# A change to a kernel

A Trainium2 kernel in raw Bass. Each change is traced through the code before it is run; then its result is given, and at the end why.

## The inputs

From the reference program:

~~~python
kernel_name = 'mk_hybrid_d1_jaxref_r8_c53c1b'
~~~

The reference program's inputs, by name, type and shape:

~~~text
L0_attn_a_input_tensor: float32 [8, 256, 128]
L0_attn_a_qkv_weight: float32 [384, 128]
L0_attn_a_qkv_bias: float32 [384]
L0_attn_a_out_weight: float32 [128, 128]
L0_attn_a_out_bias: float32 [128]
L0_attn_b_Wkqv: float32 [16, 128, 264]
L0_attn_b_bkqv: float32 [16, 264]
L0_attn_b_Wp: float32 [128, 128]
L0_attn_b_bp: float32 [128]
L0_ffn_router_w: float32 [8, 128]
L0_ffn_router_b: float32 [8]
L0_ffn_gate_w: float32 [8, 512, 128]
L0_ffn_up_w: float32 [8, 512, 128]
L0_ffn_down_w: float32 [8, 128, 512]
~~~

## The kernel

This version passes the check below. Parts that the changes do not touch are left out, as marked.

~~~python
from contextlib import ExitStack
import concourse.bass as bass
from concourse import mybir
ALU = mybir.AluOpType
ACT = mybir.ActivationFunctionType
AX_X = mybir.AxisListType.X
F32 = mybir.dt.float32
F32R = mybir.dt.float32r
BF16 = mybir.dt.bfloat16
I32 = mybir.dt.int32
# ... lines 11 to 17 stand in the diff
QUAD = 32
VCOLS = 16
# ... lines 20 to 55 stand in the diff
        def _(act):
            if "scalar_first" in work:
                work["scalar_first"](act)
            act.wait_ge(std_in, 1)
            act.activation(rstd, rstd, ACT.Sqrt).then_inc(std_out, 1)
            if "scalar" in work:
                work["scalar"](act)
        for name in ("sync", "gpsimd", "tensor"):
            if name in work:
                {"sync": block.sync, "gpsimd": block.gpsimd, "tensor": block.tensor}[name](work[name])
def attention(nc, kept, causal, x_res, mean_var, rstd, stats, cst, ident, ident_bf, causal_bf, weights, split_w=None):
    scale = float((D if causal else DH) ** -0.5)
    UNITS = HEADS // 2 if causal else 4
    with ExitStack() as ctx:
        tag = "c" if causal else "a"
        def sb(name, shape, dt):
            return ctx.enter_context(nc.sbuf_tensor(f"{tag}_{name}", shape, dt))
        def sem(name):
            return kept.enter_context(nc.semaphore(f"{tag}_{name}"))
        WCOLS = HEADS * P if causal else 2 * GROUPS * 3 * QUAD
        w_hi = sb("w_hi", [P, WCOLS], F32R)
        w_lo = sb("w_lo", [P, WCOLS], F32R)
        V_COLS = P + HEADS if causal else P
# ... lines 79 to 84 left out
        loaded, hi_made = sem("loaded"), sem("hi_made")
        def load(sp):
            for dst, name in ((wv, "wv"), (wo, "wo"), (bv, "bv"), (bo, "bo")):
                sp.dma_start(dst[:, :], weights[name]).then_inc(loaded, 16)
        if causal:
            with (nc.sbuf_tensor("c_wqT", [P, HEADS, P], F32) as wqT, nc.sbuf_tensor("c_wkT", [P, HEADS, P], F32) as wkT,
                  nc.sbuf_tensor("c_bq", [P, HEADS], F32) as bq, nc.sbuf_tensor("c_bk", [P, HEADS], F32) as bk,
                  nc.sbuf_tensor("c_bqk", [P, HEADS], F32) as bqk,
                  nc.psum_tensor("c_ps_m", [P, HEADS * P], F32) as ps_m, nc.psum_tensor("c_ps_c", [P, 512], F32) as ps_c):
                bqk_made, w_made = sem("bqk_made"), sem("w_made")
                def load_all(sp):
                    load(sp)
                    for dst, name in ((wqT[:, :, :], "wqT"), (wkT[:, :, :], "wkT"), (bq[:, :], "bq"), (bk[:, :], "bk")):
                        sp.dma_start(dst, weights[name]).then_inc(loaded, 16)
# ... lines 99 to 145 left out
        TWO = range(2)
        xn = sb("xn", [P, CH, P], F32)
# ... lines 148 to 169 left out
        def bank(name, n=1):
# ... lines 171 to 174 left out
        ps_x = bank("ps_x")
        ps_p = [bank(f"ps_p{i}") for i in TWO]
        consts_set = sem("consts_set")
        xn_ready, xt_done, xhi_ready, xlo_ready = sem("xn_ready"), sem("xt_done"), sem("xhi_ready"), sem("xlo_ready")
# ... lines 179 to 229 left out
        with nc.Block() as block:
# ... lines 231 to 409 left out
            def _(pe):
# ... lines 411 to 499 left out
                def end(b, p, c, part, i):
                    n = CH * b + c
                    if part == 0:
                        pe.wait_ge(o_kept, GROUPS * (b + 1))
# ... lines 504 to 512 left out
                    elif part == 1:
                        pe.wait_ge(att_done, n + 1)
                        pe.transpose(ps_x[:, 0:P], att[:, :, :].rearrange("p h d -> p (h d)"), ident).then_inc(att_t_done, 1)
                    else:
                        pe.wait_ge(att_t_kept, n + 1)
                        pe.matmul(ps_x[:, 0:P], att_t[:, :], wo[:, :], start=True, stop=True).then_inc(out_done, 1)
# ... lines 519 to 538 stand in the diff
            left = rb("left", shape, F32)
            chosen = rb("chosen", [P, TOPK] + shape[1:], F32)
            both = rb("both", shape, BF16)
            key = rb("key", shape, F32)
            top = rb("top", [P, TOPK, TILES], F32)
            rank = rb("rank", [P, TOPK, TILES], F32)
# ... lines 545 to 551 stand in the diff
            end_tile = rb("end_tile", [P, EXPERTS], F32)
# ... lines 553 to 570 stand in the diff
                    def then(instruction):
# ... lines 572 to 584 stand in the diff
                    for k in range(TOPK):
                        then(dve.tensor_reduce(top[:, k, :], src[:, :, :], AX_X, ALU.max))
                        then(dve.tensor_tensor(key[:, :, :], src[:, :, :], wide(top[:, k, :]), ALU.is_equal))
# ... lines 588 to 590 left out
                        if k == 0:
                            then(dve.scalar_tensor_tensor(out=left[:, :, :].rearrange("p t e -> p (t e)"),
                                                          in0=chosen[:, 0, :, :].rearrange("p t e -> p (t e)"),
                                                          scalar=-3.0e38, in1=logits[:, :, :].rearrange("p t e -> p (t e)"),
                                                          op0=ALU.mult, op1=ALU.add))
# ... lines 596 to 626 stand in the diff
                        act.wait_ge(xt_done, q + 1)
                        act.copy(xt[:, q * TPB:(q + 1) * TPB, :], ps_t[q][:, :].rearrange("p (t k) -> p t k", k=P)
# ... lines 629 to 634 stand in the diff
                        pe.wait_ge(xn_ready, (q + 1) * TPB)
                        for t in range(TPB):
                            last = pe.transpose(ps_t[q][:, t * P:(t + 1) * P], xn[:, q * TPB + t, :], ident)
                        last.then_inc(xt_done, 1)
                    for t in range(TILES):
                        if t % TPB == 0:
                            pe.wait_ge(xt_kept, t // TPB + 1)
                        last = pe.matmul(ps_l[:, t * EXPERTS:(t + 1) * EXPERTS], xt[:, t, :], router_w[:, :],
# ... lines 643 to 821 stand in the diff
            return ctx.enter_context(nc.sbuf_tensor(name, shape, dt))
        def sem(name):
            return ctx.enter_context(nc.semaphore(name))
        x_res = sb("x_res", [P, TILES, P], F32)
        consts = sb("consts", [P, CONST_COLS], F32)
        mean_var = sb("mean_var", [P, TILES, 2], F32)
        stats = sb("stats", [P, TILES, 6], F32)
        rstd = sb("rstd", [P, TILES], F32)
        ones_bf, below_bf, ident_bf, causal_bf = (sb(n, [P, P], BF16) for n in ("ones_bf", "below_bf", "ident_bf", "causal_bf"))
        gate_w = [sb(f"gate_{n}", [P, EXPERTS, FF], F32R) for n in ("hi", "lo")]
        up_w = [sb(f"up_{n}", [P, EXPERTS, FF], F32R) for n in ("hi", "lo")]
# ... lines 833 to 846 stand in the diff
                    sp.dma_start(consts[:, :], ins["consts"]).then_inc(small, 16)
                    sp.dma_start(to_cast[:, :, :], ins["cast"]).then_inc(small, 16)
# ... lines 849 to 874 stand in the diff
            def _(sp):
                sp.dma_start(out.rearrange("(t p) d -> p t d", p=P), x_res[:, :, :]).then_inc(stored, 16)
# ... lines 877 to 898 stand in the diff
    from concourse.bass_utils import run_bass_kernel_spmd
    a = {k: np.asarray(v) for k, v in inputs.items()}
    wide = lambda v: np.ascontiguousarray(np.broadcast_to(v[None, :], (P, v.shape[0])))
    qkv, qkv_b = a["L0_attn_a_qkv_weight"], a["L0_attn_a_qkv_bias"]
    def groups(w):
        w = w.reshape(GROUPS, 1, QUAD, -1)
        return np.broadcast_to(w, (GROUPS, 3, QUAD, w.shape[-1])).reshape(GROUPS * 3 * QUAD, -1)
# ... lines 906 to 914 stand in the diff
        "gate_w": a["L0_ffn_gate_w"].transpose(2, 0, 1).reshape(P, -1),
        "up_w": a["L0_ffn_up_w"].transpose(2, 0, 1).reshape(P, -1),
# ... lines 917 to 928 left out
    ins = {k: nc.dram_tensor(f"in_{k}", v.shape, mybir.dt.from_np(v.dtype), kind="ExternalInput").ap()
# ... lines 930 to 934 left out
~~~

## The check

Each version is built for the chip and then run in the instruction-level simulator with its race detector on. The run must end, and the outputs must be finite and agree with the reference within bounds. A version can fail by a data race, a semaphore race, a deadlock, NaN or inf, wrong values, a read of memory that it has not written, or a refusal by the build. The simulator fills memory that was never written with NaN and refuses most reads of bytes that still belong to an earlier tile.

## Change 1, to the kernel above

~~~diff
--- before.py
+++ after.py
@@ -11,7 +11,8 @@
 U32 = mybir.dt.uint32
 P = 128
 BATCH, SEQ, D = 8, 256, 128
-TILES = BATCH * SEQ // P
+TOKENS = BATCH * SEQ
+TILES = TOKENS // P
 CH = SEQ // P
 HEADS, DH = 16, 8
 GROUPS = 4
@@ -20,36 +21,38 @@
 EXPERTS, TOPK, FF = 8, 2, 512
 FCH = FF // P
 SLOT_TILES = TILES * TOPK + EXPERTS
+RING = 4
 LN_EPS = 1e-5
 MASKED = -1.0e30
-_WIDTHS = dict(ident=P, ones=P, head=HEADS, group=GROUPS, rank=EXPERTS, full=TILES,
-               upto=EXPERTS * EXPERTS, tile_no=SLOT_TILES)
-CONST, _at = {}, 0
-for _name, _width in _WIDTHS.items():
-    CONST[_name] = (_at, _at + _width)
-    _at += _width
-CONST_COLS = _at
+def columns(widths):
+    at, where = 0, {}
+    for name, width in widths.items():
+        where[name] = (at, at + width)
+        at += width
+    return where, at
+CONST, CONST_COLS = columns(dict(ident=P, ones=P, head=HEADS, group=GROUPS))
+MOE_CONST, MOE_COLS = columns(dict(rank=EXPERTS, full=TILES, upto=EXPERTS * EXPERTS, tile_no=SLOT_TILES, row_no=P,
+                                   part_no=1, pair_no=TOPK * TILES, pad_row=SLOT_TILES))
 def behind(eng, sem, value):
     if isinstance(value, int) and value <= 0:
         return
     eng.wait_ge(sem, value)
 def layer_norm_stats(nc, sem, x_res, mean_var, stats, rstd, work):
-    moments, std_in, std_out, rstd_done = sem("moments"), sem("std_in"), sem("std_out"), sem("rstd_done")
-    stats_done = sem("stats_done")
+    moments, std_in, std_out = sem("moments"), sem("std_in"), sem("std_out")
     with nc.Block() as block:
         @block.vector
         def _(dve):
             if "vector_first" in work:
                 work["vector_first"](dve)
             for t in range(TILES):
-                dve.bn_stats(stats[:, t, :], x_res[:, t, :]).then_inc(stats_done, 1)
-            dve.wait_ge(stats_done, TILES)
+                dve.bn_stats(stats[:, t, :], x_res[:, t, :]).then_inc(moments, 1)
+            dve.wait_ge(moments, TILES)
             for t in range(TILES):
                 dve.bn_aggr(mean_var[:, t, :], stats[:, t, :]).then_inc(moments, 1)
-            dve.wait_ge(moments, TILES)
+            dve.wait_ge(moments, 2 * TILES)
             dve.tensor_scalar(rstd, mean_var[:, :, 1], LN_EPS, None, ALU.add).then_inc(std_in, 1)
             dve.wait_ge(std_out, 1)
-            dve.reciprocal(rstd, rstd).then_inc(rstd_done, 1)
+            dve.reciprocal(rstd, rstd)
             if "vector" in work:
                 work["vector"](dve)
         @block.scalar
@@ -519,20 +522,36 @@
                 pipeline(dict(norm=norm, v=v, project=project, spread_k=nothing, scores=scores, split=nothing,
                               shifted=shifted, values=values, end=end, shift=shift_), pe.Fori)
 def experts(nc, kept, layer, x_res, mean_var, rstd, stats, cst, ident, ones_bf, below_bf, gate_w, up_w, down_w, router_w,
-            router_b, slots_dram, y_dram, slots_zeroed):
+            router_b, moe_consts, xn_dram, y_dram, rings):
     with ExitStack() as ctx:
         def sb(name, shape, dt):
             return ctx.enter_context(nc.sbuf_tensor(f"m{layer}_{name}", shape, dt))
         def sem(name):
             return kept.enter_context(nc.semaphore(f"m{layer}_{name}"))
-        layer_norm_stats(nc, sem, x_res, mean_var, stats, rstd[:, :], {})
+        tables = sb("tables", [P, MOE_COLS], F32)
+        tables_in = sem("tables_in")
+        def load_tables(sp):
+            sp.dma_start(tables[:, :], moe_consts).then_inc(tables_in, 16)
+            sp.wait_ge(tables_in, 16)
+        layer_norm_stats(nc, sem, x_res, mean_var, stats, rstd[:, :], {"sync": load_tables})
+        def table(name):
+            return tables[:, MOE_CONST[name][0]:MOE_CONST[name][1]]
         gates = sb("gates", [P, TOPK, TILES], F32)
-        slot_u = sb("slot_u", [P, TOPK, TILES], U32)
         tile_expert = sb("tile_expert", [P, SLOT_TILES], I32)
+        src_row = sb("src_row", [P, SLOT_TILES], U32)
+        dst_row = sb("dst_row", [P, SLOT_TILES], U32)
+        xs = [sb(f"xs{j}", [P, P], F32) for j in range(RING)]
+        in_landed, out_landed, got, first_added, second_added = rings
+        BEFORE = 16 * layer * (SLOT_TILES // RING)
         shape = [P, TILES, EXPERTS]
+        def gather(pool, t):
+            pool.indirect_dma_start(out=xs[t % RING][:, :], out_offset=None, in_=xn_dram[:, :],
+                                    in_offset=bass.IndirectOffsetOnAxis(ap=src_row[:, t:t + 1], axis=0)
+                                    ).then_inc(in_landed[t % RING], 16)
         with ExitStack() as rctx:
             def rb(name, shape, dt):
                 return rctx.enter_context(nc.sbuf_tensor(f"m{layer}_{name}", shape, dt))
+            PAIRS = TOPK * TILES
             xn = rb("xn", [P, TILES, P], F32)
             xt = rb("xt", [P, TILES, P], F32)
             logits = rb("logits", shape, F32)
@@ -545,7 +564,6 @@
             drop = rb("drop", [P, TILES], F32)
             ex = rb("ex", [P, TILES], F32)
             den = rb("den", [P, TILES], F32)
-            total = rb("total", [P, EXPERTS], F32)
             over = rb("over", [P, EXPERTS, TILES], F32)
             n_tiles = rb("n_tiles", [P, EXPERTS], F32)
             upto = rb("upto", [P, EXPERTS, EXPERTS], F32)
@@ -553,18 +571,39 @@
             first_slot = rb("first_slot", [P, EXPERTS], F32)
             place = rb("place", shape, F32)
             placed = rb("placed", [P, TOPK] + shape[1:], F32)
-            slot_f = rb("slot_f", [P, TOPK, TILES], F32)
+            slot_f = rb("slot_f", [P, PAIRS], F32)
+            slot_i = rb("slot_i", [P, PAIRS], I32)
+            in_tile_i = rb("in_tile_i", [P, PAIRS], I32)
+            tile_i = rb("tile_i", [P, PAIRS], I32)
+            in_tile = rb("in_tile", [P, PAIRS], F32)
+            tile_of = rb("tile_of", [P, PAIRS], F32)
+            row_is = rb("row_is", [P, PAIRS, P], BF16)
+            tile_is = rb("tile_is", [P, PAIRS, SLOT_TILES], F32)
+            named = rb("named", [P, PAIRS, 2, SLOT_TILES], BF16)
+            found = rb("found", [P, SLOT_TILES], F32)
+            second = rb("second", [P, SLOT_TILES], F32)
+            padding = rb("padding", [P, SLOT_TILES], F32)
+            token = rb("token", [P, SLOT_TILES], F32)
             past = rb("past", [P, SLOT_TILES, EXPERTS], F32)
             te_f = rb("te_f", [P, SLOT_TILES], F32)
             ps_t = [rctx.enter_context(nc.psum_tensor(f"m{layer}_ps_t{i}", [P, 512], F32)) for i in range(4)]
             ps_l = rctx.enter_context(nc.psum_tensor(f"m{layer}_ps_l", [P, 512], F32))
             ps_n = rctx.enter_context(nc.psum_tensor(f"m{layer}_ps_n", [P, 512], F32))
             ps_c = rctx.enter_context(nc.psum_tensor(f"m{layer}_ps_c", [P, 512], F32))
+            ps_w = rctx.enter_context(nc.psum_tensor(f"m{layer}_ps_w", [P, 512], F32))
             xn_ready, xt_done, xt_kept, logits_done = sem("xn_ready"), sem("xt_done"), sem("xt_kept"), sem("logits_done")
             link, gap_ready, ex_done = sem("link"), sem("gap_ready"), sem("ex_done")
-            both_ready, counted, slots_ready, sent = sem("both_ready"), sem("counted"), sem("slots_ready"), sem("sent")
+            both_ready, counted, xn_written = sem("both_ready"), sem("counted"), sem("xn_written")
+            tiles_known, row_known, named_lo, named_hi, found_done, rows_ready = (
+                sem("tiles_known"), sem("row_known"), sem("named_lo"), sem("named_hi"), sem("found_done"), sem("rows_ready"))
             TPB = 4
             with nc.Block() as block:
+                @block.sync
+                def _(sp):
+                    for q in range(TILES // TPB):
+                        sp.wait_ge(xn_ready, (q + 1) * TPB)
+                        sp.dma_start(xn_dram[q * TPB * P:(q + 1) * TPB * P, :].rearrange("(t p) d -> p t d", p=P),
+                                     xn[:, q * TPB:(q + 1) * TPB, :]).then_inc(xn_written, 16)
                 @block.vector
                 def _(dve):
                     done = [0]
@@ -572,13 +611,13 @@
                         done[0] += 1
                         instruction.then_inc(link, 1)
                         dve.wait_ge(link, done[0])
-                    with dve.Fori(0, TILES) as t:
-                        dve.tensor_scalar(xn[:, t, :], x_res[:, t, :], mean_var[:, bass.ds(t, 1), 0],
-                                          rstd[:, bass.ds(t, 1)], ALU.subtract, ALU.mult).then_inc(xn_ready, 1)
+                    for t in range(TILES):
+                        dve.tensor_scalar(xn[:, t, :], x_res[:, t, :], mean_var[:, t, 0:1], rstd[:, t:t + 1],
+                                          ALU.subtract, ALU.mult).then_inc(xn_ready, 1)
                     dve.wait_ge(logits_done, 1)
                     wide = lambda a: a.unsqueeze(2).to_broadcast(shape)
                     rb_wide = router_b[:, :].unsqueeze(1).to_broadcast(shape)
-                    rank_wide = cst("rank").unsqueeze(1).to_broadcast(shape)
+                    rank_wide = table("rank").unsqueeze(1).to_broadcast(shape)
                     then(dve.tensor_tensor(logits[:, :, :], ps_l[:, 0:TILES * EXPERTS].rearrange("p (t e) -> p t e", e=EXPERTS),
                                            rb_wide, ALU.add))
                     src = logits
@@ -596,31 +635,53 @@
                             src = left
                     dve.tensor_tensor(both[:, :, :], chosen[:, 0, :, :], chosen[:, 1, :, :], ALU.add).then_inc(both_ready, 1)
                     dve.tensor_tensor(drop[:, :], top[:, 1, :], top[:, 0, :], ALU.subtract).then_inc(gap_ready, 1)
+                    dve.wait_ge(counted, 1)
+                    then(dve.tensor_tensor(over[:, :, :], ps_c[:, 0:EXPERTS].unsqueeze(2).to_broadcast([P, EXPERTS, TILES]),
+                                           table("full").unsqueeze(1).to_broadcast([P, EXPERTS, TILES]), ALU.is_gt))
+                    then(dve.tensor_reduce(n_tiles[:, :], over[:, :, :], AX_X, ALU.add))
+                    then(dve.tensor_tensor(upto[:, :, :], n_tiles[:, :].unsqueeze(1).to_broadcast([P, EXPERTS, EXPERTS]),
+                                           table("upto").rearrange("p (a b) -> p a b", b=EXPERTS), ALU.mult))
+                    then(dve.tensor_reduce(end_tile[:, :], upto[:, :, :], AX_X, ALU.add))
+                    then(dve.tensor_tensor(first_slot[:, :], end_tile[:, :], n_tiles[:, :], ALU.subtract))
+                    then(dve.tensor_scalar(first_slot[:, :], first_slot[:, :], float(P), None, ALU.mult))
+                    dve.wait_ge(counted, 2)
+                    then(dve.tensor_tensor(place[:, :, :], ps_n[:, 0:TILES * EXPERTS].rearrange("p (t e) -> p t e", e=EXPERTS),
+                                           first_slot[:, :].unsqueeze(1).to_broadcast(shape), ALU.add))
+                    then(dve.tensor_tensor(placed[:, :, :, :], chosen[:, :, :, :],
+                                           place[:, :, :].unsqueeze(1).to_broadcast([P, TOPK] + shape[1:]), ALU.mult))
+                    then(dve.tensor_reduce(slot_f[:, :], placed[:, :, :, :].rearrange("p k t e -> p (k t) e"), AX_X, ALU.add))
+                    then(dve.tensor_copy(slot_i[:, :], slot_f[:, :]))
+                    then(dve.tensor_scalar(tile_i[:, :], slot_i[:, :], P.bit_length() - 1, None, ALU.arith_shift_right))
+                    then(dve.tensor_scalar(in_tile_i[:, :], slot_i[:, :], P - 1, None, ALU.bitwise_and))
+                    then(dve.tensor_copy(tile_of[:, :], tile_i[:, :]))
+                    then(dve.tensor_copy(in_tile[:, :], in_tile_i[:, :]))
+                    dve.tensor_tensor(tile_is[:, :, :], tile_of[:, :].unsqueeze(2).to_broadcast([P, PAIRS, SLOT_TILES]),
+                                      table("tile_no").unsqueeze(1).to_broadcast([P, PAIRS, SLOT_TILES]), ALU.is_equal
+                                      ).then_inc(tiles_known, 1)
+                    for k in range(TOPK):
+                        half = slice(k * TILES, (k + 1) * TILES)
+                        dve.tensor_tensor(row_is[:, half, :], in_tile[:, half].unsqueeze(2).to_broadcast([P, TILES, P]),
+                                          table("row_no").unsqueeze(1).to_broadcast([P, TILES, P]), ALU.is_equal
+                                          ).then_inc(row_known, 1)
+                    then(dve.tensor_tensor(past[:, :, :], table("tile_no").unsqueeze(2).to_broadcast([P, SLOT_TILES, EXPERTS]),
+                                           end_tile[:, :].unsqueeze(1).to_broadcast([P, SLOT_TILES, EXPERTS]), ALU.is_ge))
+                    then(dve.tensor_reduce(te_f[:, :], past[:, :, :], AX_X, ALU.add))
+                    then(dve.tensor_scalar(tile_expert[:, :], te_f[:, :], float(EXPERTS - 1), None, ALU.min))
+                    dve.wait_ge(found_done, 1)
+                    hi, lo = ps_w[:, SLOT_TILES:2 * SLOT_TILES], found
+                    then(dve.tensor_copy(found[:, :], ps_w[:, 0:SLOT_TILES]))
+                    then(dve.scalar_tensor_tensor(out=found[:, :], in0=hi, scalar=float(P), in1=lo[:, :], op0=ALU.mult, op1=ALU.add))
+                    dve.tensor_scalar(second[:, :], found[:, :], float(P + TOKENS), float(TOKENS), ALU.is_ge, ALU.mult)
+                    then(dve.tensor_scalar(token[:, :], found[:, :], float(P), 0.0, ALU.subtract, ALU.max))
+                    dve.tensor_tensor(src_row[:, :], token[:, :], second[:, :], ALU.subtract).then_inc(rows_ready, 1)
+                    then(dve.scalar_tensor_tensor(out=padding[:, :], in0=found[:, :], scalar=0.0, in1=table("pad_row"),
+                                                  op0=ALU.is_equal, op1=ALU.mult))
+                    then(dve.scalar_tensor_tensor(out=dst_row[:, :], in0=found[:, :], scalar=float(P), in1=padding[:, :],
+                                                  op0=ALU.subtract, op1=ALU.add))
                     dve.wait_ge(ex_done, 1)
                     then(dve.tensor_scalar(den[:, :], ex[:, :], 1.0, None, ALU.add))
                     then(dve.reciprocal(gates[:, 0, :], den[:, :]))
                     then(dve.tensor_tensor(gates[:, 1, :], gates[:, 0, :], ex[:, :], ALU.mult))
-                    dve.wait_ge(counted, 1)
-                    then(dve.tensor_copy(total[:, :], ps_c[:, 0:EXPERTS]))
-                    then(dve.tensor_tensor(over[:, :, :], total[:, :].unsqueeze(2).to_broadcast([P, EXPERTS, TILES]),
-                                           cst("full").unsqueeze(1).to_broadcast([P, EXPERTS, TILES]), ALU.is_gt))
-                    then(dve.tensor_reduce(n_tiles[:, :], over[:, :, :], AX_X, ALU.add))
-                    then(dve.tensor_tensor(upto[:, :, :], n_tiles[:, :].unsqueeze(1).to_broadcast([P, EXPERTS, EXPERTS]),
-                                           cst("upto").rearrange("p (a b) -> p a b", b=EXPERTS), ALU.mult))
-                    then(dve.tensor_reduce(end_tile[:, :], upto[:, :, :], AX_X, ALU.add))
-                    then(dve.tensor_tensor(first_slot[:, :], end_tile[:, :], n_tiles[:, :], ALU.subtract))
-                    then(dve.tensor_scalar(first_slot[:, :], first_slot[:, :], float(P), None, ALU.mult))
-                    then(dve.tensor_tensor(place[:, :, :], ps_n[:, 0:TILES * EXPERTS].rearrange("p (t e) -> p t e", e=EXPERTS),
-                                           first_slot[:, :].unsqueeze(1).to_broadcast(shape), ALU.add))
-                    for k in range(TOPK):
-                        then(dve.tensor_tensor(placed[:, k, :, :], chosen[:, k, :, :], place[:, :, :], ALU.mult))
-                        then(dve.tensor_reduce(slot_f[:, k, :], placed[:, k, :, :], AX_X, ALU.add))
-                    dve.tensor_copy(slot_u[:, :, :], slot_f[:, :, :]).then_inc(slots_ready, 1)
-                    then(dve.tensor_tensor(past[:, :, :], cst("tile_no").unsqueeze(2).to_broadcast([P, SLOT_TILES, EXPERTS]),
-                                           end_tile[:, :].unsqueeze(1).to_broadcast([P, SLOT_TILES, EXPERTS]), ALU.is_ge))
-                    then(dve.tensor_reduce(te_f[:, :], past[:, :, :], AX_X, ALU.add))
-                    then(dve.tensor_scalar(te_f[:, :], te_f[:, :], float(EXPERTS - 1), None, ALU.min))
-                    then(dve.tensor_copy(tile_expert[:, :], te_f[:, :]))
                 @block.scalar
                 def _(act):
                     for q in range(TILES // TPB):
@@ -629,6 +690,8 @@
                                  ).then_inc(xt_kept, 1)
                     act.wait_ge(gap_ready, 1)
                     act.activation(ex[:, :], drop[:, :], ACT.Exp).then_inc(ex_done, 1)
+                    act.wait_ge(tiles_known, 1)
+                    act.activation(named[:, :, 0, :], tile_is[:, :, :], ACT.Copy, scale=table("part_no")).then_inc(named_lo, 1)
                 @block.tensor
                 def _(pe):
                     for q in range(TILES // TPB):
@@ -643,179 +706,188 @@
                                          start=True, stop=True)
                     last.then_inc(logits_done, 1)
                     pe.wait_ge(both_ready, 1)
+                    for t in range(TILES):
+                        last = pe.matmul(ps_c[:, 0:EXPERTS], ones_bf, both[:, t, :], start=(t == 0), stop=(t == TILES - 1))
+                    last.then_inc(counted, 1)
                     before = ps_n[:, 0:TILES * EXPERTS].rearrange("p (t e) -> p t e", e=EXPERTS)
                     pe.matmul(before, below_bf, both[:, :, :], start=True, stop=False)
                     for t in range(TILES - 1):
                         n = TILES - 1 - t
-                        pe.matmul(before[:, t + 1:TILES, :], ones_bf, both[:, t:t + 1, :].to_broadcast([P, n, EXPERTS]),
-                                  start=False, stop=(t == TILES - 2))
-                    for t in range(TILES):
-                        last = pe.matmul(ps_c[:, 0:EXPERTS], ones_bf, both[:, t, :], start=(t == 0), stop=(t == TILES - 1))
+                        last = pe.matmul(before[:, t + 1:TILES, :], ones_bf, both[:, t:t + 1, :].to_broadcast([P, n, EXPERTS]),
+                                         start=False, stop=(t == TILES - 2))
                     last.then_inc(counted, 1)
+                    pe.wait_ge(named_lo, 1)
+                    pe.wait_ge(named_hi, 1)
+                    for j in range(PAIRS):
+                        if j % TILES == 0:
+                            pe.wait_ge(row_known, j // TILES + 1)
+                        last = pe.matmul(ps_w[:, 0:2 * SLOT_TILES], row_is[:, j, :],
+                                         named[:, j, :, :].rearrange("p n a -> p (n a)"),
+                                         start=(j == 0), stop=(j == PAIRS - 1))
+                    last.then_inc(found_done, 1)
                 @block.gpsimd
                 def _(pool):
-                    if slots_zeroed is not None:
-                        pool.wait_ge(slots_zeroed, 16)
-                    pool.wait_ge(slots_ready, 1)
-                    for t in range(TILES):
-                        for k in range(TOPK):
-                            pool.indirect_dma_start(
-                                out=slots_dram[:, :], out_offset=bass.IndirectOffsetOnAxis(ap=slot_u[:, k, t:t + 1], axis=0),
-                                in_=xn[:, t, :], in_offset=None).then_inc(sent, 16)
-                    pool.wait_ge(sent, 16 * TILES * TOPK)
+                    pool.wait_ge(tiles_known, 1)
+                    pool.tensor_tensor(named[:, :, 1, :], tile_is[:, :, :],
+                                       table("pair_no").unsqueeze(2).to_broadcast([P, PAIRS, SLOT_TILES]), ALU.mult
+                                       ).then_inc(named_hi, 1)
+                    pool.wait_ge(xn_written, 16 * (TILES // TPB))
+                    pool.wait_ge(rows_ready, 1)
+                    for t in range(RING):
+                        gather(pool, t)
         with ExitStack() as ectx:
             def eb(name, shape, dt):
                 return ectx.enter_context(nc.sbuf_tensor(f"m{layer}_{name}", shape, dt))
             TWO = range(2)
-            xs = [eb(f"xs{p}", [P, P], F32) for p in TWO]
+            HALF = FF // 2
             xs_hi = [eb(f"xs_hi{p}", [P, P], F32R) for p in TWO]
             xs_lo = [eb(f"xs_lo{p}", [P, P], F32R) for p in TWO]
             act_g = [eb(f"act_g{p}", [P, FF], F32) for p in TWO]
             hid = [eb(f"hid{p}", [P, FF], F32) for p in TWO]
-            hid_t = [eb(f"hid_t{p}", [P, FCH, P], F32) for p in TWO]
-            ys = [eb(f"ys{p}", [P, P], F32) for p in TWO]
+            hid_t = [eb(f"hid_t{p}", [P, FF], F32) for p in TWO]
+            ys = [eb(f"ys{j}", [P, P], F32) for j in range(RING)]
+            y = eb("y", [P, TOPK, TILES, P], F32)
             ps = [ectx.enter_context(nc.psum_tensor(f"m{layer}_ps{i}", [P, 512], F32)) for i in range(8)]
             ps_g, ps_u, ps_h, ps_x, ps_y = ps[0:2], ps[2:4], ps[4:6], ps[6], ps[7]
-            in_landed = [sem(f"in_landed{p}") for p in TWO]
-            out_landed = [sem(f"out_landed{p}") for p in TWO]
-            t_done, hi_ready, lo_ready, gu_done, silu_done = (
-                sem("t_done"), sem("hi_ready"), sem("lo_ready"), sem("gu_done"), sem("silu_done"))
-            hid_ready, ht_done, ht_kept, y_done, y_kept = (
-                sem("hid_ready"), sem("ht_done"), sem("ht_kept"), sem("y_done"), sem("y_kept"))
+            t_done, hi_ready, lo_ready, gate_done, up_done, silu_done = (
+                sem("t_done"), sem("hi_ready"), sem("lo_ready"), sem("gate_done"), sem("up_done"), sem("silu_done"))
+            hid_ready, ht_done, front_kept, back_kept, y_done, y_kept = (
+                sem("hid_ready"), sem("ht_done"), sem("front_kept"), sem("back_kept"), sem("y_done"), sem("y_kept"))
+            QUADS = SLOT_TILES // RING
+            def quads(step, Fori):
+                for j in range(RING):
+                    step(0, j)
+                with Fori(1, QUADS - 1) as quad:
+                    for j in range(RING):
+                        step(quad, j)
+                for j in range(RING):
+                    step(QUADS - 1, j)
             with nc.Block() as block:
-                @block.sync
-                def _(sp):
-                    def load(pair):
-                        for p in TWO:
-                            t = 2 * pair + p
-                            behind(sp, t_done, t - 1)
-                            sp.dma_start(xs[p][:, :], slots_dram[bass.ds(t * P, P), :]).then_inc(in_landed[p], 16)
-                    load(0)
-                    with sp.Fori(1, SLOT_TILES // 2) as pair:
-                        load(pair)
                 @block.tensor
                 def _(pe):
-                    def first(t, pair, p):
-                        pe.wait_ge(in_landed[p], 16 * pair + 16)
-                        behind(pe, lo_ready, t)
-                        pe.transpose(ps_x[:, 0:P], xs[p][:, :], ident).then_inc(t_done, 1)
-                        e = pe.value_load(tile_expert[0:1, bass.ds(t, 1)], min_val=0, max_val=EXPERTS - 1)
-                        pe.wait_ge(lo_ready, t + 1)
-                        behind(pe, hid_ready, t - 1)
-                        for out, w in ((ps_g[p], gate_w), (ps_u[p], up_w)):
-                            pe.matmul(out[:, :], xs_hi[p][:, :], w[0][:, e, :], start=True, stop=False)
-                            pe.matmul(out[:, :], xs_hi[p][:, :], w[1][:, e, :], start=False, stop=False)
-                            last = pe.matmul(out[:, :], xs_lo[p][:, :], w[0][:, e, :], start=False, stop=True)
-                        last.then_inc(gu_done, 1)
-                    def second(t, p):
-                        pe.wait_ge(hid_ready, t + 1)
+                    expert = [None, None]
+                    def load_expert(t):
+                        return pe.value_load(tile_expert[0:1, bass.ds(t, 1)], min_val=0, max_val=EXPERTS - 1)
+                    def turn(t, quad, j):
+                        pe.wait_ge(in_landed[j % RING], BEFORE + 16 * (quad + j // RING) + 16)
+                        pe.transpose(ps_x[:, 0:P], xs[j % RING][:, :], ident).then_inc(t_done, 1)
+                    def product(out, p, w):
+                        pe.matmul(out[:, :], xs_hi[p][:, :], w[0][:, expert[0], :], start=True, stop=False)
+                        pe.matmul(out[:, :], xs_hi[p][:, :], w[1][:, expert[0], :], start=False, stop=False)
+                        return pe.matmul(out[:, :], xs_lo[p][:, :], w[0][:, expert[0], :], start=False, stop=True)
+                    def back(t, p):
                         for f in range(FCH):
-                            last = pe.transpose(ps_h[p][:, f * P:(f + 1) * P], hid[p][:, f * P:(f + 1) * P], ident)
+                            last = pe.transpose(ps_h[f // 2][:, (f % 2) * P:(f % 2 + 1) * P], hid[p][:, f * P:(f + 1) * P], ident)
                         last.then_inc(ht_done, 1)
-                    def third(t, p):
-                        e = pe.value_load(tile_expert[0:1, bass.ds(t, 1)], min_val=0, max_val=EXPERTS - 1)
-                        pe.wait_ge(ht_kept, t + 1)
+                    def down(t, p):
+                        pe.wait_ge(front_kept, t + 1)
+                        pe.wait_ge(back_kept, t + 1)
                         behind(pe, y_kept, t)
                         for f in range(FCH):
-                            last = pe.matmul(ps_y[:, 0:P], hid_t[p][:, f, :], down_w[:, e, f * P:(f + 1) * P],
-                                             start=(f == 0), stop=(f == FCH - 1))
+                            last = pe.matmul(ps_y[:, 0:P], hid_t[p][:, f * P:(f + 1) * P],
+                                             down_w[:, expert[1], f * P:(f + 1) * P], start=(f == 0), stop=(f == FCH - 1))
                         last.then_inc(y_done, 1)
-                    first(0, 0, 0)
-                    first(1, 0, 1)
-                    second(0, 0)
-                    third(0, 0)
-                    with pe.Fori(1, SLOT_TILES // 2) as pair:
-                        for p in TWO:
-                            t = 2 * pair + p
-                            first(t, pair, p)
-                            second(t - 1, 1 - p)
-                            third(t - 1, 1 - p)
-                    second(SLOT_TILES - 1, 1)
-                    third(SLOT_TILES - 1, 1)
+                    def step(quad, j):
+                        t, p = RING * quad + j, j % 2
+                        first = isinstance(t, int) and t == 0
+                        final = isinstance(t, int) and t == SLOT_TILES - 1
+                        expert[1] = expert[0] if j else (None if first else load_expert(t - 1))
+                        expert[0] = load_expert(t)
+                        pe.wait_ge(lo_ready, t + 1)
+                        product(ps_g[p], p, gate_w).then_inc(gate_done, 1)
+                        if not first:
+                            pe.wait_ge(hid_ready, t)
+                            back(t - 1, 1 - p)
+                        if not final:
+                            turn(t + 1, quad, j + 1)
+                        product(ps_u[p], p, up_w).then_inc(up_done, 1)
+                        if not first:
+                            down(t - 1, 1 - p)
+                    turn(0, 0, 0)
+                    quads(step, pe.Fori)
+                    expert[1] = expert[0]
+                    pe.wait_ge(hid_ready, SLOT_TILES)
+                    back(SLOT_TILES - 1, 1)
+                    down(SLOT_TILES - 1, 1)
                 @block.scalar
                 def _(act):
+                    def high(t, p):
+                        act.wait_ge(t_done, t + 1)
+                        act.copy(xs_hi[p][:, :], ps_x[:, 0:P]).then_inc(hi_ready, 1)
                     def front(t, p):
-                        act.wait_ge(t_done, t + 1)
-                        behind(act, gu_done, t - 1)
-                        act.copy(xs_hi[p][:, :], ps_x[:, 0:P]).then_inc(hi_ready, 1)
-                    def middle(t, p):
-                        act.wait_ge(gu_done, t + 1)
+                        act.wait_ge(ht_done, t + 1)
+                        act.copy(hid_t[p][:, 0:HALF], ps_h[0][:, 0:HALF]).then_inc(front_kept, 1)
+                    def step(quad, j):
+                        t, p = RING * quad + j, j % 2
+                        act.wait_ge(gate_done, t + 1)
                         act.activation(act_g[p][:, :], ps_g[p][:, :], ACT.Silu).then_inc(silu_done, 1)
-                    def back(t, p):
-                        act.wait_ge(ht_done, t + 1)
-                        act.copy(hid_t[p][:, :, :], ps_h[p][:, :].rearrange("p (f k) -> p f k", k=P)).then_inc(ht_kept, 1)
-                    front(0, 0)
-                    front(1, 1)
-                    middle(0, 0)
-                    back(0, 0)
-                    with act.Fori(1, SLOT_TILES // 2) as pair:
-                        for p in TWO:
-                            t = 2 * pair + p
-                            front(t, p)
-                            middle(t - 1, 1 - p)
-                            back(t - 1, 1 - p)
-                    middle(SLOT_TILES - 1, 1)
-                    back(SLOT_TILES - 1, 1)
+                        if not (isinstance(t, int) and t == 0):
+                            front(t - 1, 1 - p)
+                        if not (isinstance(t, int) and t == SLOT_TILES - 1):
+                            high(t + 1, 1 - p)
+                    high(0, 0)
+                    quads(step, act.Fori)
+                    front(SLOT_TILES - 1, 1)
                 @block.vector
                 def _(dve):
-                    def front(t, p):
+                    def low(t, p):
                         dve.wait_ge(hi_ready, t + 1)
                         dve.tensor_tensor(xs_lo[p][:, :], ps_x[:, 0:P], xs_hi[p][:, :].bitcast(F32),
                                           ALU.subtract).then_inc(lo_ready, 1)
-                    def middle(t, p):
+                    def rest(t, p):
+                        dve.wait_ge(ht_done, t + 1)
+                        dve.tensor_copy(hid_t[p][:, HALF:FF], ps_h[1][:, 0:HALF]).then_inc(back_kept, 1)
+                    def keep(quad, j, t):
+                        dve.wait_ge(y_done, t + 1)
+                        if not (isinstance(quad, int) and quad == 0):
+                            dve.wait_ge(out_landed[j], BEFORE + 16 * quad)
+                        dve.tensor_copy(ys[(j - 1) % RING][:, :], ps_y[:, 0:P]).then_inc(y_kept, 1)
+                    def step(quad, j):
+                        t, p = RING * quad + j, j % 2
+                        first = isinstance(t, int) and t == 0
+                        if not first:
+                            rest(t - 1, 1 - p)
+                        if not (isinstance(t, int) and t == SLOT_TILES - 1):
+                            low(t + 1, 1 - p)
                         dve.wait_ge(silu_done, t + 1)
+                        dve.wait_ge(up_done, t + 1)
                         dve.tensor_tensor(hid[p][:, :], ps_u[p][:, :], act_g[p][:, :], ALU.mult).then_inc(hid_ready, 1)
-                    def back(t, pair, p):
-                        dve.wait_ge(y_done, t + 1)
-                        behind(dve, out_landed[p], 16 * pair)
-                        dve.tensor_copy(ys[p][:, :], ps_y[:, 0:P]).then_inc(y_kept, 1)
-                    def both_tiles(pair):
-                        for p in TWO:
-                            t = 2 * pair + p
-                            front(t, p)
-                            middle(t - 1, 1 - p)
-                            back(t - 1, pair if p else pair - 1, 1 - p)
-                    front(0, 0)
-                    front(1, 1)
-                    middle(0, 0)
-                    back(0, 0, 0)
-                    both_tiles(1)
-                    with dve.Fori(2, SLOT_TILES // 2) as pair:
-                        both_tiles(pair)
-                    middle(SLOT_TILES - 1, 1)
-                    back(SLOT_TILES - 1, SLOT_TILES // 2 - 1, 1)
+                        if not first:
+                            keep(quad, j, t - 1)
+                    low(0, 0)
+                    quads(step, dve.Fori)
+                    rest(SLOT_TILES - 1, 1)
+                    keep(QUADS, 0, SLOT_TILES - 1)
+                    for t in range(TILES):
+                        if t % 4 == 0:
+                            dve.wait_ge(got[t // 4], 16 * TOPK * (layer + 1))
+                        dve.scalar_tensor_tensor(out=x_res[:, t, :], in0=y[:, 0, t, :], scalar=gates[:, 0, t:t + 1],
+                                                 in1=x_res[:, t, :], op0=ALU.mult, op1=ALU.add).then_inc(first_added, 1)
+                        if t % 4 == 3:
+                            for u in range(t - 3, t + 1):
+                                dve.wait_ge(first_added, layer * TILES + u + 1)
+                                dve.scalar_tensor_tensor(out=x_res[:, u, :], in0=y[:, 1, u, :], scalar=gates[:, 1, u:u + 1],
+                                                         in1=x_res[:, u, :], op0=ALU.mult, op1=ALU.add).then_inc(second_added, 1)
                 @block.gpsimd
                 def _(pool):
-                    with pool.Fori(0, SLOT_TILES // 2) as pair:
-                        for p in TWO:
-                            t = 2 * pair + p
-                            pool.wait_ge(y_kept, t + 1)
-                            pool.dma_start(y_dram[bass.ds(t * P, P), :], ys[p][:, :]).then_inc(out_landed[p], 16)
-                    for p in TWO:
-                        pool.wait_ge(out_landed[p], 16 * (SLOT_TILES // 2))
-        with ExitStack() as cctx:
-            y = cctx.enter_context(nc.sbuf_tensor(f"m{layer}_y", [P, TOPK, TILES, P], F32))
-            got = [sem(f"got{t}") for t in range(TILES // 4)]
-            first_added, second_added = sem("first_added"), sem("second_added")
-            with nc.Block() as block:
-                @block.gpsimd
-                def _(pool):
-                    for t in range(TILES):
+                    for t in range(SLOT_TILES + 2):
+                        if t + RING < SLOT_TILES:
+                            pool.wait_ge(t_done, t + 1)
+                            gather(pool, t + RING)
+                        if t >= 2:
+                            pool.wait_ge(y_kept, t - 1)
+                            pool.indirect_dma_start(
+                                out=y_dram[:, :], out_offset=bass.IndirectOffsetOnAxis(ap=dst_row[:, t - 2:t - 1], axis=0),
+                                in_=ys[(t - 2) % RING][:, :], in_offset=None).then_inc(out_landed[(t - 2) % RING], 16)
+                @block.sync
+                def _(sp):
+                    for j in range(RING):
+                        sp.wait_ge(out_landed[j], BEFORE + 16 * QUADS)
+                    for q in range(TILES // 4):
                         for k in range(TOPK):
-                            pool.indirect_dma_start(
-                                out=y[:, k, t, :], out_offset=None, in_=y_dram[:, :],
-                                in_offset=bass.IndirectOffsetOnAxis(ap=slot_u[:, k, t:t + 1], axis=0)).then_inc(got[t // 4], 16)
-                @block.vector
-                def _(dve):
-                    for t in range(TILES):
-                        if t % 4 == 0:
-                            dve.wait_ge(got[t // 4], 16 * TOPK * 4)
-                        dve.scalar_tensor_tensor(out=x_res[:, t, :], in0=y[:, 0, t, :], scalar=gates[:, 0, t:t + 1],
-                                                 in1=x_res[:, t, :], op0=ALU.mult, op1=ALU.add).then_inc(first_added, 1)
-                    for t in range(TILES):
-                        dve.wait_ge(first_added, t + 1)
-                        dve.scalar_tensor_tensor(out=x_res[:, t, :], in0=y[:, 1, t, :], scalar=gates[:, 1, t:t + 1],
-                                                 in1=x_res[:, t, :], op0=ALU.mult, op1=ALU.add).then_inc(second_added, 1)
+                            rows = y_dram[k * TOKENS + q * 4 * P:k * TOKENS + (q + 1) * 4 * P, :]
+                            sp.dma_start(y[:, k, q * 4:(q + 1) * 4, :], rows.rearrange("(t p) d -> p t d", p=P)
+                                         ).then_inc(got[q], 16)
 def hybrid_kernel(nc, ins, out):
     with ExitStack() as ctx:
         def sb(name, shape, dt):
@@ -833,14 +905,13 @@
         down_w = sb("down_w", [P, EXPERTS, FF], F32)
         router_w = sb("router_w", [P, EXPERTS], F32)
         router_b = sb("router_b", [P, EXPERTS], F32)
-        slots_dram = nc.dram_tensor("slots_dram", (SLOT_TILES * P, D), F32, kind="Internal").ap()
-        y_dram = nc.dram_tensor("y_dram", (SLOT_TILES * P, D), F32, kind="Internal").ap()
-        slots_zeroed = sem("slots_zeroed")
+        xn_dram = nc.dram_tensor("xn_dram", (TOKENS, D), F32, kind="Internal").ap()
+        y_dram = nc.dram_tensor("y_dram", (TOPK * TOKENS + SLOT_TILES * P, D), F32, kind="Internal").ap()
         def cst(name):
             return consts[:, CONST[name][0]:CONST[name][1]]
         ident = cst("ident")
-        small, big, zeros_set, cast = sem("small"), sem("big"), sem("zeros_set"), sem("cast")
-        with (nc.sbuf_tensor("zeros", [P, SLOT_TILES * P], F32) as zeros, nc.sbuf_tensor("to_cast", [P, 2, P], F32) as to_cast):
+        small, big, cast = sem("small"), sem("big"), sem("cast")
+        with nc.sbuf_tensor("to_cast", [P, 2, P], F32) as to_cast:
             with nc.Block() as block:
                 @block.sync
                 def _(sp):
@@ -849,26 +920,22 @@
                     sp.dma_start(x_res[:, :, :], ins["x"].rearrange("(t p) d -> p t d", p=P)).then_inc(small, 16)
                     sp.dma_start(router_w[:, :], ins["router_w"]).then_inc(small, 16)
                     sp.dma_start(router_b[:, :], ins["router_b"]).then_inc(small, 16)
-                    sp.wait_ge(zeros_set, 1)
-                    sp.dma_start(slots_dram.rearrange("(p a) d -> p (a d)", p=P), zeros[:, :]).then_inc(slots_zeroed, 16)
                     sp.wait_ge(small, 5 * 16)
-                    sp.wait_ge(slots_zeroed, 16)
-                @block.gpsimd
-                def _(pool):
-                    pool.memset(zeros[:, :], 0.0).then_inc(zeros_set, 1)
                 @block.vector
                 def _(dve):
                     dve.wait_ge(small, 5 * 16)
                     for dst, src in ((ones_bf, cst("ones")), (ident_bf, ident), (below_bf, to_cast[:, 0, :]), (causal_bf, to_cast[:, 1, :])):
                         dve.tensor_copy(dst[:, :], src).then_inc(cast, 1)
+        rings = ([sem(f"in_landed{j}") for j in range(RING)], [sem(f"out_landed{j}") for j in range(RING)],
+                 [sem(f"got{q}") for q in range(TILES // 4)], sem("first_added"), sem("second_added"))
         moe = (x_res, mean_var, rstd, stats, cst, ident, ones_bf[:, :], below_bf[:, :], gate_w, up_w, down_w, router_w,
-               router_b, slots_dram, y_dram)
+               router_b, ins["moe_consts"], xn_dram, y_dram, rings)
         attn = (x_res, mean_var, rstd, stats, cst, ident, ident_bf[:, :], causal_bf[:, :])
         attention(nc, ctx, False, *attn, {k[2:]: v for k, v in ins.items() if k.startswith("a_")},
                   (gate_w, up_w, big, (ins["gate_w"], ins["up_w"], ins["down_w"]), down_w))
-        experts(nc, ctx, 0, *moe, slots_zeroed)
+        experts(nc, ctx, 0, *moe)
         attention(nc, ctx, True, *attn, {k[2:]: v for k, v in ins.items() if k.startswith("c_")})
-        experts(nc, ctx, 1, *moe, None)
+        experts(nc, ctx, 1, *moe)
         stored = sem("stored")
         with nc.Block() as block:
             @block.sync
@@ -877,22 +944,26 @@
                 sp.wait_ge(stored, 16)
 def constants():
     import numpy as np
-    c = np.zeros((P, CONST_COLS), np.float32)
-    def put(name, value):
-        c[:, CONST[name][0]:CONST[name][1]] = value
+    c, m = np.zeros((P, CONST_COLS), np.float32), np.zeros((P, MOE_COLS), np.float32)
+    def put(array, where, name, value):
+        array[:, where[name][0]:where[name][1]] = value
     i = np.arange(P)
-    put("ident", np.eye(P))
-    put("ones", 1.0)
-    put("head", i[:, None] - 3 * QUAD == np.arange(HEADS)[None, :])
-    put("group", (i[:, None] % QUAD) // DH == np.arange(GROUPS)[None, :])
-    put("rank", EXPERTS - np.arange(EXPERTS))
-    put("full", P * np.arange(TILES))
+    put(c, CONST, "ident", np.eye(P))
+    put(c, CONST, "ones", 1.0)
+    put(c, CONST, "head", i[:, None] - 3 * QUAD == np.arange(HEADS)[None, :])
+    put(c, CONST, "group", (i[:, None] % QUAD) // DH == np.arange(GROUPS)[None, :])
+    put(m, MOE_CONST, "rank", EXPERTS - np.arange(EXPERTS))
+    put(m, MOE_CONST, "full", P * np.arange(TILES))
     e = np.arange(EXPERTS)
-    put("upto", (e[None, :] <= e[:, None]).astype(np.float32).reshape(1, -1))
-    put("tile_no", np.arange(SLOT_TILES))
+    put(m, MOE_CONST, "upto", (e[None, :] <= e[:, None]).astype(np.float32).reshape(1, -1))
+    put(m, MOE_CONST, "tile_no", np.arange(SLOT_TILES))
+    put(m, MOE_CONST, "row_no", i)
+    put(m, MOE_CONST, "part_no", i[:, None])
+    put(m, MOE_CONST, "pair_no", 1 + np.arange(TOPK * TILES))
+    put(m, MOE_CONST, "pad_row", P + TOPK * TOKENS + P * np.arange(SLOT_TILES)[None, :] + i[:, None])
     below = i[:, None] < i[None, :]
     causal = np.where(i[None, :] <= i[:, None], 0.0, MASKED)
-    return c, np.stack([below, causal], 1).astype(np.float32)
+    return c, m, np.stack([below, causal], 1).astype(np.float32)
 def kernel(**inputs):
     import numpy as np
     import concourse.bacc as bacc
@@ -906,9 +977,9 @@
     bqk = np.zeros((P, 2 * GROUPS), np.float32)
     bqk[0:3 * QUAD] = np.concatenate([groups(qkv_b[0:D, None]), groups(qkv_b[D:2 * D, None])]).reshape(2 * GROUPS, 3 * QUAD).T
     kqv, kqv_b = a["L0_attn_b_Wkqv"], a["L0_attn_b_bkqv"]
-    consts, cast = constants()
+    consts, moe_consts, cast = constants()
     arrays = {
-        "consts": consts, "cast": cast,
+        "consts": consts, "cast": cast, "moe_consts": moe_consts,
         "x": a["L0_attn_a_input_tensor"].reshape(TILES * P, D),
         "router_w": a["L0_ffn_router_w"].T,
         "router_b": wide(a["L0_ffn_router_b"]),
~~~

### Trace

1. Diff inventory.
- Header: `TOKENS`=2048, `RING`=4, constants split into `CONST` and `MOE_CONST`; SLOT_TILES=40.
- `layer_norm_stats`: `stats_done` and `rstd_done` go, `moments` counts both passes.
- `experts` set-up: `tables`, `src_row`, `dst_row`, four `xs`, shared ring semaphores, `gather`.
- Routing buffers: `named`, `row_is`, `tile_is`, `ps_w`; a sync stream stores `xn` to `xn_dram`.
- Vector: routing reordered, integer split of the slot, row lists.
- ScalarE, tensor, gpsimd: `named` halves, `ps_w` matmuls, first four gathers.
- Expert block: new software pipeline over 8 banks, scatter to `y_dram`, final add in the same block.
- `hybrid_kernel`, constants, inputs: zeroing removed, `moe_consts` added.

2. Statistics. Sixteen `bn_stats` take `moments` to 16, `dve.wait_ge(moments, TILES)` passes, sixteen `bn_aggr` take it to 32, and `2 * TILES` is waited. No aggregate can satisfy the first wait, being issued after it. `rstd_done` had no wait in the printed lines and was local, so its removal takes away no order; `rstd` is read by `experts` only in a later Block.

3. Tables. `load_tables` runs through `"sync"` in the loop over names and waits 16 before that Block ends. Widths 8+16+64+40+128+1+32+40 = 329 fp32. All eight names are filled by `put(m, ...)`. `moe_consts` is not caught by the `a_` or `c_` prefixes. The `moe` tuple order matches the signature. The `small` count stays five DMAs, 80.

4. PSUM in routing: `ps_t` four, `ps_l`, `ps_n`, `ps_c`, `ps_w`: eight full banks. `counted` 1 now means `ps_c`, 2 means `ps_n`. VectorE reads `ps_c` while TensorE writes `ps_n`: separate banks, so no collision.

5. Arithmetic of the row lists. For pair j and partition p, the matmul over p of `row_is[:, j, :]` with `named[:, j, :, :]` puts p in column s and j+1 in column 40+s of row r. `found` = 128(j+1)+p. For j=0, p=5: 133, `token`=5, `second`=0. For j=31, p=127: 4223, token 4095, `second`=2048, source 2047, destination 4095. For an empty slot: `found`=0, token max(−128,0)=0, destination −128+128+4096+128s+r, at most 9215 with 9216 rows. Values up to 127 and 32 are exact in bf16. Destinations are unique, and padded rows gather row 0, which is written.

6. Are same-engine reads covered? `second` carries no increment, and `src_row` reads it. The `token` instruction lies between and is waited through `link`. The Trainium skill calls the VectorE queue strict FIFO and reports that a semaphore or one intervening op removes the stale read. Covered. `tile_is` and `row_is` are read only by other engines, behind `tiles_known` and `row_known` 1 and 2.

7. New operands. `named[:, :, 0, :]` comes from ScalarE with a [P,1] scale, `named[:, :, 1, :]` from GpSimd with only SBUF operands; the bytes are disjoint 80-byte runs. TensorE waits `named_lo` and `named_hi`. The integer shift and mask act on I32 tiles in SBUF; the Trainium skill says shifts and AND work on raw bits. `placed` has three free dimensions. In the `found` operation only `hi` is in PSUM. Nothing here is illegal.

8. `xn_dram`. The sync stream issues four DMAs after `xn_ready` 4, 8, 12, 16. The pool waits the sum, 64, then `rows_ready`. Only the full total is waited, so shared counting is harmless. This also finishes the reads of `xn` before its space goes to the expert buffers; `xs` lives outside that scope.

9. Input ring. Each slot gets 10 gathers a layer, 160, which is `BEFORE` for layer 1. `turn(t+1, quad, j+1)` with j=3 uses slot 0 and quad+1: for t=3 it waits 32 on slot 0, the second gather there. The gather for t+4 waits `t_done` t+1, so one transfer per semaphore is in flight.

10. PE first trips. `turn(0)`, gate(0) after `lo_ready` 1, `turn(1)`, up(0). Then gate(1) after `lo_ready` 2, `hid_ready` 1, back(0), `turn(2)`, up(1), down(0). ScalarE step 0: Silu, `high(1)` on `t_done` 2. VectorE step 0: `low(1)`, then hid(0). VectorE step 1: `rest(0)`, `low(2)`, hid(1), `keep` of tile 0. Every awaited event is issued earlier on its own queue, so no cycle shows. The last step skips `turn(40)`, `high(40)` and `low(40)`; tile 39 is finished after the loop.

11. Reuse of buffers at a middle tile t. `ps_x`: `turn(t+1)` follows `lo_ready` t+1, which follows both readers. `ps_g[p]` and `ps_u[p]`: the `hid_ready` t−1 wait of step t−1 covers readers of t−2. `xs_hi[1-p]`: `high(t+1)` follows gate_done t+1, and the skill says matmuls complete in program order, so up(t−1) is finished. `ps_h`: back(t−1) follows down(t−2), which waited both kept semaphores; ScalarE and VectorE read different banks. `hid_t[1-p]`: down(t−3) precedes back(t−1). `act_g[p]`: gate(t) is behind hid(t−2). `hid[p]`: `rest(t-1)` waited `ht_done` t.

12. Output ring suspicion: `keep` waits `out_landed[j]` yet writes `ys[(j - 1) % RING]`. Is the wait on the wrong slot? At quad 2, j=1 the tile is T=8 in slot 0; its previous store is tile 4, but the wait of 32 on slot 1 names tile 5. The preceding step, quad 2 j=0, waited 32 on slot 0, the second store there, which is tile 4. For j=0, T=7, slot 3: quad 1 j=3 waited 16 on slot 3, tile 3. At the end T=39: quad 9 j=3 waited BEFORE+144 on slot 3, tile 35. So T waits T−3, and the step before covered T−4.

13. Does that stricter wait deadlock? Store T−3 is issued at pool trip T−1 after `y_kept` T−2, already given, and the gather there needs `t_done` T, also given. For the final T=39 it is tile 36, trip 38. It progresses.

14. Tail. Sync waits BEFORE+160 on all four output semaphores, so every row of the 4096 is written before being loaded. Two DMAs per `got[q]` make 32, then 64 in layer 1. `first_added` uses `layer * TILES + u + 1`. Layer 1's scatters follow layer 0's reads through `got`.

15. Registers and expressions: `expert[1]` is reloaded at j=0, so no value crosses the loop edge. Space falls by `zeros` at 20 KiB and gains small tiles; likely, without adding them up, no total is near the limit.

16. Forecast: no fault was found. The riskiest new access is the `ys` rewrite under a neighbour's semaphore, closed by `dve.wait_ge(out_landed[j], BEFORE + 16 * quad)` of the preceding step. Remaining risk is a builder rule on the integer or Copy-with-scale forms.

Verdict before the run: it passes the check (chance of passing: 80 in 100).

### Result

The version passed the check.

## Why change 1 passed

A near version failed with a data race:

~~~text
PsumBankConflict: PSUM bank conflict (core 0): DVE READ(m0_ps_n) and the earlier PE WRITE(m0_ps_n) both use PSUM bank 5, partitions 0-31, and nothing orders them: the earlier instruction is PE instruction #1200 and engine DVE is only synchronized with PE instructions through #1184.
Prior Instruction I-2835 :  PE Matmult out=[dt.float32@m0_ps_n_set+120:[[512, 128], [1, 8]]] in=[dt.bfloat16@m0_both_set+112:[[128, 128], [1, 8]], dt.bfloat16@ones_bf_set:[[128, 128], [1, 128]]] start_tensor_calc=False stop_tensor_calc=True tile_size=(128, 128) tile_position=(0, 0)  update:S[m0_counted]++1
[cut]
~~~

From that version to this one:

~~~diff
--- before.py
+++ after.py
@@ -645,4 +645,5 @@
                     then(dve.tensor_tensor(first_slot[:, :], end_tile[:, :], n_tiles[:, :], ALU.subtract))
                     then(dve.tensor_scalar(first_slot[:, :], first_slot[:, :], float(P), None, ALU.mult))
+                    dve.wait_ge(counted, 2)
                     then(dve.tensor_tensor(place[:, :, :], ps_n[:, 0:TILES * EXPERTS].rearrange("p (t e) -> p t e", e=EXPERTS),
                                            first_slot[:, :].unsqueeze(1).to_broadcast(shape), ALU.add))
~~~

The change splits one count into two. Before it, TensorE finished the `ps_n` matmuls, then the `ps_c` matmuls, and a single `last.then_inc(counted, 1)` covered both. Now the 16 `ps_c` matmuls come first and raise `counted` to 1. The `below_bf` matmul and 15 `ones_bf` matmuls into `ps_n` follow and raise it to 2.

VectorE starts early on `ps_c` after `dve.wait_ge(counted, 1)`, while TensorE may still write `ps_n`. That overlap is safe because the tensors occupy different banks. The danger is the later read of `ps_n` into `place`, which `dve.wait_ge(counted, 2)` keeps right.

The near version lacks only that line. Its message names a DVE read of `m0_ps_n` and PE write #1200, both in bank 5, with DVE synchronized only through #1184. The gap of 16 equals the 16 `ps_n` matmuls, and the printed prior instruction carries `m0_counted`++1, the second increment.

The Trainium skill's PSUM page gives the rule: two different engines touching one bank and 32-partition quadrant must be kept apart by a semaphore. It also says matmuls complete in program order, so the increment on the last one covers all 16. In the kernel before the change, the single late increment protected this read.

On a chip. No chip run of this version is shown, and a pass in the simulator leaves that open.

The trace in hindsight. The forecast was right. Step 4 came nearest: it states that `counted` 2 means `ps_n` and separates the `ps_c` read from the `ps_n` writes by bank. It never follows the later `ps_n` read or quotes `dve.wait_ge(counted, 2)`, and the last step ranks the `ys` ring as riskiest instead.

Step 15 is false in "gains small tiles". `row_is` takes 8192 bytes per partition, `tile_is` 5120 and `named` 5120, 18432 together, and the 16384-byte `y` now shares its scope with the expert buffers. Its "no total is near the limit" was not added up and is false too: the tensors of the causal attention and those kept for the whole kernel together take about 206 KiB per partition of about 208 KiB.

The pass settles the doubt of step 16 about builder rules for the integer and scaled Copy forms, which step 7 had called legal, and the simulator found no race in the `ys` reuse of step 12.

To carry over. When a change reorders two matmul groups and signals them separately on one semaphore so that a reader can start early, check that each later PSUM read waits for the count of the last matmul into its own bank.
